# A change to a kernel

A Trainium2 kernel in Tile for eight cores. Each change is traced through the code before it is run; then its result is given, and at the end why.

## The reference

~~~python
import numpy as np
import jax
import jax.numpy as jnp
def _softmax(x, axis=-1):
    return jax.nn.softmax(x, axis=axis)
def _gelu(x):
    return jax.nn.gelu(x, approximate=True)
def _silu(x):
    return jax.nn.silu(x)
def _sigmoid(x):
    return jax.nn.sigmoid(x)
def _layernorm(x, axis=-1, eps=1e-05):
    m = jnp.mean(x, axis=axis, keepdims=True)
    v = jnp.var(x, axis=axis, keepdims=True)
    return (x - m) / jnp.sqrt(v + eps)
def _scatter_add(tgt, idx, src, axis=0):
    return tgt.at[idx].add(src)
def _segment_sum(src, seg, n):
    return jax.ops.segment_sum(src, seg, n)
kernel_name = 'mk_flamingo_gated_d1_seqx_r8_20ba4e'
def setup_float32(seed: int=0):
    np.random.seed(seed)
    _w = jnp.asarray
    def _rec_inputs():
        import jax
        import jax.numpy as jnp
        _rk = jax.random.key(0)
        x = -0.0003929 + 0.9999 * jax.random.normal(jax.random.fold_in(_rk, 1), (1, 1024, 128), jnp.float32)
        _lenS = 1024 - jax.random.randint(jax.random.fold_in(_rk, 7), (1,), 0, max(1, 1024 // 4) + 1, jnp.int32)
        _lenS2 = 6404 - jax.random.randint(jax.random.fold_in(_rk, 8), (1,), 0, max(1, 6404 // 4) + 1, jnp.int32)
        _ctx_768P = jax.random.normal(jax.random.fold_in(_rk, 11), (1, 16, 96), jnp.float32)
        _ctx_768c = jax.random.dirichlet(jax.random.fold_in(_rk, 511), 0.3 * jnp.ones((16,), jnp.float32), (1, 6404))
        _ctx_768t = jnp.einsum('bsk,bkd->bsd', _ctx_768c, _ctx_768P)
        _ctx_768t = _ctx_768t * jax.lax.rsqrt(jnp.mean(jnp.square(_ctx_768t)) + 1e-12) * 0.953939
        ctx_768 = -7.36909e-05 + 0.999899 * (_ctx_768t + 0.3 * jax.random.normal(jax.random.fold_in(_rk, 611), (1, 6404, 96), jnp.float32))
        _g = jax.random.normal(jax.random.fold_in(_rk, 9001), (2, 1), jnp.float32)
        _g = jnp.sign(_g) * jnp.maximum(jnp.abs(_g), 1.0) + (_g == 0) * 1.0
        g_xattn = _g[0]
        g_ffn = _g[1]
        return (x, ctx_768, g_xattn, g_ffn)
    x, ctx_768, g_xattn, g_ffn = _rec_inputs()
    def _L0_xattn_setup():
        import jax, jax.numpy as jnp
        import numpy as np
        IMG_DIM, TXT_DIM, HID = (128, 96, 128)
        B, LQ, LK = (8, 256, 256)
        key = jax.random.key(0)
        ks = jax.random.split(key, 8)
        s_img = 1.0 / np.sqrt(IMG_DIM)
        s_txt = 1.0 / np.sqrt(TXT_DIM)
        return {'image_features': jax.random.normal(ks[0], (B, LQ, IMG_DIM), jnp.float32), 'text_features': jax.random.normal(ks[1], (B, LK, TXT_DIM), jnp.float32), 'Wq': jax.random.uniform(ks[2], (IMG_DIM, HID), jnp.float32, -s_img, s_img), 'bq': jax.random.uniform(ks[3], (HID,), jnp.float32, -s_img, s_img), 'Wk': jax.random.uniform(ks[4], (TXT_DIM, HID), jnp.float32, -s_txt, s_txt), 'bk': jax.random.uniform(ks[5], (HID,), jnp.float32, -s_txt, s_txt), 'Wv': jax.random.uniform(ks[6], (TXT_DIM, HID), jnp.float32, -s_txt, s_txt), 'bv': jax.random.uniform(ks[7], (HID,), jnp.float32, -s_txt, s_txt)}
    _L0_xattn_all = _L0_xattn_setup()
    _L0_xattn_in = {k: v for k, v in _L0_xattn_all.items() if k in ('Wq', 'bq', 'Wk', 'bk', 'Wv', 'bv')}
    del _L0_xattn_all
    def _L0_ffn_setup():
        import jax, jax.numpy as jnp
        import numpy as np
        B, S, D = (4, 256, 128)
        EXP = 4
        H = EXP * D
        E = 8
        TOP_K = 2
        key = jax.random.key(0)
        ks = jax.random.split(key, 8)
        scale1 = 1.0 / np.sqrt(D)
        scale2 = 1.0 / np.sqrt(H)
        x = jax.random.normal(ks[0], (B, S, D), dtype=jnp.float32)
        W1 = jax.random.uniform(ks[1], (E, D, H), jnp.float32, -scale1, scale1)
        b1 = jax.random.uniform(ks[2], (E, H), jnp.float32, -scale1, scale1)
        W2 = jax.random.uniform(ks[3], (E, H, D), jnp.float32, -scale2, scale2)
        b2 = jax.random.uniform(ks[4], (E, D), jnp.float32, -scale2, scale2)
        Wr = jax.random.uniform(ks[5], (D, E), jnp.float32, -scale1, scale1)
        br = jax.random.uniform(ks[6], (E,), jnp.float32, -scale1, scale1)
        return {'input_emb': x, 'W1': W1, 'b1': b1, 'W2': W2, 'b2': b2, 'Wr': Wr, 'br': br}
    _L0_ffn_all = _L0_ffn_setup()
    _L0_ffn_in = {k: v for k, v in _L0_ffn_all.items() if k in ('W1', 'b1', 'W2', 'b2', 'Wr', 'br')}
    del _L0_ffn_all
    return {'x': x, 'ctx_768': ctx_768, 'g_xattn': g_xattn, 'g_ffn': g_ffn, 'L0_xattn_Wq': _L0_xattn_in['Wq'], 'L0_xattn_bq': _L0_xattn_in['bq'], 'L0_xattn_Wk': _L0_xattn_in['Wk'], 'L0_xattn_bk': _L0_xattn_in['bk'], 'L0_xattn_Wv': _L0_xattn_in['Wv'], 'L0_xattn_bv': _L0_xattn_in['bv'], 'L0_ffn_W1': _L0_ffn_in['W1'], 'L0_ffn_b1': _L0_ffn_in['b1'], 'L0_ffn_W2': _L0_ffn_in['W2'], 'L0_ffn_b2': _L0_ffn_in['b2'], 'L0_ffn_Wr': _L0_ffn_in['Wr'], 'L0_ffn_br': _L0_ffn_in['br']}
def reference_float32(x, ctx_768, g_xattn, g_ffn, L0_xattn_Wq, L0_xattn_bq, L0_xattn_Wk, L0_xattn_bk, L0_xattn_Wv, L0_xattn_bv, L0_ffn_W1, L0_ffn_b1, L0_ffn_W2, L0_ffn_b2, L0_ffn_Wr, L0_ffn_br):
    import jax
    import jax.numpy as jnp
    def _L0_xattn_ref(image_features, text_features, Wq, bq, Wk, bk, Wv, bv):
        import jax, jax.numpy as jnp
        import numpy as np
        IMG_DIM, TXT_DIM, HID = (128, 96, 128)
        B, LQ, LK = (8, 256, 256)
        query = jnp.einsum('bqi,ih->bqh', image_features, Wq) + bq
        key = jnp.einsum('bkt,th->bkh', text_features, Wk) + bk
        value = jnp.einsum('bkt,th->bkh', text_features, Wv) + bv
        scale = 1.0 / jnp.sqrt(jnp.asarray(HID, query.dtype))
        scores = jnp.einsum('bqh,bkh->bqk', query, key) * scale
        weights = jax.nn.softmax(scores, axis=-1)
        attended = jnp.einsum('bqk,bkh->bqh', weights, value)
        return attended
    def _L0_ffn_ref(input_emb, W1, b1, W2, b2, Wr, br):
        import jax, jax.numpy as jnp
        import numpy as np
        B, S, D = (4, 256, 128)
        EXP = 4
        H = EXP * D
        E = 8
        TOP_K = 2
        logits = jnp.einsum('bsd,de->bse', input_emb, Wr) + br
        route_w = jax.nn.softmax(logits, axis=-1)
        _, topk_idx = jax.lax.top_k(route_w, TOP_K)
        mask = jax.nn.one_hot(topk_idx, E, dtype=route_w.dtype).sum(-2)
        routed = route_w * mask
        routed = routed / routed.sum(axis=-1, keepdims=True)
        h = jax.nn.relu(jnp.einsum('bsd,edh->ebsh', input_emb, W1) + b1[:, None, None, :])
        expert_out = jnp.einsum('ebsh,ehd->ebsd', h, W2) + b2[:, None, None, :]
        return jnp.einsum('bse,ebsd->bsd', routed, expert_out)
    x = x + jnp.tanh(g_xattn[0]) * _L0_xattn_ref(_layernorm(x, axis=-1), ctx_768, L0_xattn_Wq, L0_xattn_bq, L0_xattn_Wk, L0_xattn_bk, L0_xattn_Wv, L0_xattn_bv)
    x = x + jnp.tanh(g_ffn[0]) * _L0_ffn_ref(_layernorm(x, axis=-1), L0_ffn_W1, L0_ffn_b1, L0_ffn_W2, L0_ffn_b2, L0_ffn_Wr, L0_ffn_br)
    return x
_drawn_inputs = setup_float32
def setup_float32(seed=0):
    import zlib
    import numpy as np
    out = dict(_drawn_inputs(seed))
    spreads = {}
    factors = {'L0_xattn_bq': 8.0, 'L0_xattn_bk': 8.0, 'L0_ffn_b1': 4.13, 'L0_ffn_b2': 3.433}
    for name, (base, spread) in spreads.items():
        noise = np.random.default_rng([zlib.crc32(name.encode()), seed]).standard_normal(out[name].shape)
        drawn = base * np.exp(spread * noise) if base else spread * noise
        out[name] = jnp.asarray(drawn.astype(out[name].dtype))
    for name, factor in factors.items():
        out[name] = (out[name] * factor).astype(out[name].dtype)
    return out
def setup_inputs():
    return {k: jnp.asarray(v).astype(jnp.bfloat16) for k, v in setup_float32(0).items()}
def reference(**inputs):
    out = reference_float32(**{k: v.astype(jnp.float32) for k, v in inputs.items()})
    return jax.tree.map(lambda v: v.astype(jnp.bfloat16), out)
~~~

## The kernel

This version passes the check below.

~~~python
from concourse import mybir
from concourse.masks import make_identity
F32 = mybir.dt.float32
BF16 = mybir.dt.bfloat16
ACT = mybir.ActivationFunctionType
ALU = mybir.AluOpType
AX = mybir.AxisListType
ET = mybir.EngineType
def input_shard_spec():
    return {"x": (None, ("core_a", "core_b", "hbm"), None)}
def kernel(tc, ins, outs):
    nc = tc.nc
    x, ctx = ins["x"], ins["ctx_768"]
    out = outs[0]
    D, T, E, H = 128, 96, 8, 512
    sizes = [4, 8, 8, 8, 8, 8, 4, 3]
    G = len(sizes)
    first = [sum(sizes[:g]) for g in range(G)]
    scale = 128.0 ** -0.5
    act, dve, pe, pool, sp = nc.scalar, nc.vector, nc.tensor, nc.gpsimd, nc.sync
    with tc.sbuf_pool(name="sb", bufs=1) as sb, tc.psum_pool(name="P", bufs=1) as P:
        cnt = [0]
        def bank(b, shape, dt, n="t"):
            cnt[0] += 1
            nm = "%s_%d" % (n, cnt[0])
            return P.tile(shape, dt, offset=2048 * b, name=nm, tag=nm)
        def S(shape, dt, n):
            return sb.tile(shape, dt, name=n, tag=n)
        with tc.manual_schedule(engines={ET.PE, ET.Activation, ET.DVE, ET.Pool, ET.SP}):
            x_bf = S([128, D], BF16, "x_bf")
            wq = S([128, 128], BF16, "wq")
            wk = S([96, 128], BF16, "wk")
            bq = S([128, 1], BF16, "bq")
            wv = S([97, 129], BF16, "wv")
            gg = S([128, 2], BF16, "gg")
            w1 = S([128, E, H], BF16, "w1")
            w2 = S([128, E, 4 * 128], BF16, "w2")
            c_view = ctx[0, 0:6400, :].rearrange("(p n) d -> p (n d)", p=128)
            c_nat = []
            def load_ctx(g):
                n0, n1 = first[g], min(50, first[g] + sizes[g])
                t = S([128, (n1 - n0) * T], BF16, "c_nat%d" % g)
                sp.dma_start(out=t[:], in_=c_view[:, n0 * T:n1 * T])
                c_nat.append(t)
            act.preload_act_table_set("natural_log_exp_and_others")
            sp.dma_start(out=x_bf[:], in_=x[0])
            sp.dma_start(out=wq[:], in_=ins["L0_xattn_Wq"][:, :])
            sp.dma_start(out=wk[:], in_=ins["L0_xattn_Wk"][:, :])
            load_ctx(0)
            for g in range(1, G):
                load_ctx(g)
            sp.dma_start(out=wv[0:96, 0:128], in_=ins["L0_xattn_Wv"][:, :])
            sp.dma_start(out=wv[96:97, 0:128], in_=ins["L0_xattn_bv"].rearrange("(o d) -> o d", o=1))
            sp.dma_start(out=gg[:, 0:1], in_=ins["g_xattn"].rearrange("(o d) -> o d", o=1).to_broadcast((128, 1)))
            sp.dma_start(out=gg[:, 1:2], in_=ins["g_ffn"].rearrange("(o d) -> o d", o=1).to_broadcast((128, 1)))
            for h in range(2):
                e = slice(4 * h, 4 * h + 4)
                sp.dma_start(out=w1[:, e, :], in_=ins["L0_ffn_W1"][e].rearrange("e d h -> d e h"))
            for h in range(2):
                e = slice(4 * h, 4 * h + 4)
                sp.dma_start(out=w2[:, e, :], in_=ins["L0_ffn_W2"][e].rearrange("e (p c) d -> p e (c d)", c=4))
            warm = S([128, 512], BF16, "warm")
            dve.memset(warm[:], 0.0)
            pool.dma_start(out=bq[:], in_=ins["L0_xattn_bq"].rearrange("(p o) -> p o", o=1))
            id_b = S([128, 128], BF16, "id_b")
            make_identity(nc, id_b[:])
            c_aug = [S([128, n, T + 1], BF16, "c_aug%d" % g) for g, n in enumerate(sizes)]
            pool.memset(c_aug[G - 1][:, 2, :], 0.0)
            pool.memset(c_aug[G - 1][0:4, 2, T:T + 1], 1.0)
            pool.dma_start(out=c_aug[G - 1][0:4, 2, 0:T], in_=ctx[0, 6400:6404, :])
            wr = S([128, 8], BF16, "wr")
            pool.dma_start(out=wr[:], in_=ins["L0_ffn_Wr"][:, :])
            br = S([128, 8], BF16, "br")
            pool.dma_start(out=br[:], in_=ins["L0_ffn_br"].rearrange("(o d) -> o d", o=1).to_broadcast((128, 8)))
            b1 = S([128, H], BF16, "b1")
            dve.memset(b1[:], 0.0)
            pool.dma_start(out=b1[0:8, :], in_=ins["L0_ffn_b1"][:, :])
            b2 = S([128, 128], BF16, "b2")
            dve.memset(b2[:], 0.0)
            pool.dma_start(out=b2[0:8, :], in_=ins["L0_ffn_b2"][:, :])
            eps = S([128, 1], F32, "eps")
            dve.memset(eps[:], 1e-5)
            mean_w = S([128, 128], F32, "mean_w")
            dve.memset(mean_w[:], 1.0 / 128)
            dve.memset(wv[:, 128:129], 0.0)
            dve.memset(wv[96:97, 128:129], 1.0)
            for g in range(G):
                n = min(sizes[g], 50 - first[g])
                dve.memset(c_aug[g][:, 0:n, T:T + 1], 1.0)
            def warmup(b, k, n=512):
                t = bank(b, [128, 512], F32, "warm")
                for _ in range(k):
                    pe.matmul(t[:, 0:n], warm[:, 0:128], warm[:, 0:n], start=True, stop=True)
            def ln_stats(src, tag):
                st = S([128, 6], F32, "st" + tag)
                dve.bn_stats(st[:], src)
                mv = S([128, 2], F32, "mv" + tag)
                dve.bn_aggr(mv[:], st[:])
                rs = S([128, 1], F32, "rs" + tag)
                act.activation(rs[:], mv[:, 1:2], ACT.Ln, bias=eps[:])
                act.activation(rs[:], rs[:], ACT.Exp, scale=-0.5)
                return mv, rs
            ctxT = [S([96, n * 128], BF16, "ctxT%d" % g) for g, n in enumerate(sizes)]
            tp = {}
            def transp(g, part=slice(0, 8)):
                if g not in tp:
                    tp[g] = bank((0, 1, 7)[g % 3], [96, 8, 128], BF16, "pt")
                p = tp[g]
                for n in range(sizes[g])[part]:
                    src = c_aug[G - 1][:, 2, 0:T] if first[g] + n == 50 else c_nat[g][:, n * T:(n + 1) * T]
                    pe.transpose(p[:, n, :], src, id_b[:])
                return p[:, 0:sizes[g], :].rearrange("p n k -> p (n k)")
            mv1, rs1 = ln_stats(x_bf[:], "1")
            xn = S([128, D], BF16, "xn")
            dve.tensor_scalar(xn[:], x_bf[:], mv1[:, 0:1], rs1[:], op0=ALU.subtract, op1=ALU.mult)
            warmup(2, 5)
            pw = bank(4, [128, 128], BF16)
            pe.transpose(pw[:], wq[:], id_b[:])
            wqT = S([128, 128], BF16, "wqT")
            act.copy(wqT[:], pw[:])
            warmup(2, 1)
            pw2 = bank(5, [128, 96], BF16)
            pe.transpose(pw2[:], wk[:], id_b[0:96, 0:96])
            wkT = S([128, 96], BF16, "wkT")
            act.copy(wkT[:], pw2[:])
            t0 = transp(0)
            pa = bank(4, [128, 96], F32)
            pe.matmul(pa[:], wqT[:], wkT[:], start=True, stop=True)
            am = S([128, 96], BF16, "am")
            act.activation(am[:], pa[:], ACT.Copy, scale=scale)
            px = bank(6, [128, 128], BF16)
            pe.transpose(px[:], xn[:], id_b[:])
            xnT = S([128, 128], BF16, "xnT")
            dve.tensor_copy(xnT[:], px[:])
            pc = bank(5, [96, 1], F32)
            pe.matmul(pc[:], wkT[:], bq[:], start=True, stop=True)
            cb = S([96, 1], F32, "cb")
            act.activation(cb[:], pc[:], ACT.Copy, scale=scale)
            act.copy(ctxT[0][:], t0)
            t1 = transp(1, slice(0, 4))
            pq = bank(6, [96, 128], F32)
            pe.matmul(pq[:], am[:], xnT[:], start=True, stop=True)
            qp = S([96, 128], BF16, "qp")
            dve.tensor_scalar(qp[:], pq[:], cb[:], None, op0=ALU.add)
            transp(1, slice(4, 8))
            dve.tensor_copy(ctxT[1][:], t1)
            for g in range(G):
                n = min(sizes[g], 50 - first[g])
                pool.tensor_copy(c_aug[g][:, 0:n, 0:T], c_nat[g][:].rearrange("p (n d) -> p n d", d=T))
            o = bank(6, [97, 128], F32, "o")
            pts = [S([128, n, 128], BF16, "pts%d" % g) for g, n in enumerate(sizes)]
            def pv(g):
                for n in range(sizes[g]):
                    pe.matmul(o[:], c_aug[g][:, n, :], pts[g][:, n, :], start=(g == 0 and n == 0), stop=(g == G - 1 and n == sizes[g] - 1))
            th = S([128, 2], F32, "th")
            def scores(g):
                ps = bank(2 + 2 * (g % 2), [128, 8, 128], F32, "ps")
                for n in range(sizes[g]):
                    pe.matmul(ps[:, n, :], ctxT[g][:, n * 128:(n + 1) * 128], qp[:], start=True, stop=True)
                act.activation(pts[g][:], ps[:, 0:sizes[g], :], ACT.Exp)
            for g in range(G):
                if g < G - 1:
                    scores(g)
                if g + 2 < G:
                    t = transp(g + 2)
                    dve.tensor_copy(ctxT[g + 2][:], t)
                if g == G - 2:
                    scores(G - 1)
                if g:
                    pv(g - 1)
                if g == 3:
                    act.activation(th[:], gg[:], ACT.Exp, scale=2.0)
                    dve.tensor_scalar(th[:], th[:], 1.0, None, op0=ALU.add)
                    dve.reciprocal(th[:], th[:])
                    dve.tensor_scalar(th[:], th[:], -2.0, 1.0, op0=ALU.mult, op1=ALU.add)
                    dve.tensor_scalar(wv[:, 0:128], wv[:, 0:128], th[0:97, 0:1], None, op0=ALU.mult)
                    wr_f = S([128, 8], F32, "wr_f")
                    dve.tensor_copy(wr_f[:], wr[:])
                    br_f = S([128, 8], F32, "br_f")
                    dve.tensor_copy(br_f[:], br[:])
                    id_f = S([128, 128], F32, "id_f")
                    dve.tensor_copy(id_f[:], id_b[:])
                if g == 5:
                    pm = bank(7, [128, 8], F32)
                    pe.matmul(pm[:], mean_w[:], wr_f[:], start=True, stop=True)
                    wr_c = S([128, 8], F32, "wr_c")
                    dve.tensor_sub(wr_c[:], wr_f[:], pm[:])
            pv(G - 1)
            yb = [None] * 8
            hb = [None] * 8
            hbank = [2, 3, 4, 5, 0, 1, 2, 3]
            ybank = [7, 6]
            def prefill_y(e):
                yb[e] = bank(ybank[e % 2], [128, 128], F32, "y")
                pe.matmul(yb[e][:], id_b[:, e:e + 1].to_broadcast((128, 128)), b2[:], start=True, stop=False)
            def prefill_h(e):
                hb[e] = bank(hbank[e], [128, 4, 128], F32, "h")
                for c in range(4):
                    pe.matmul(hb[e][:, c, :], b1[:, c::4], id_b[:, e:e + 1].to_broadcast((128, 128)), start=(c == 0), stop=False)
            oT = S([97, 128], BF16, "oT")
            dve.tensor_copy(oT[:], o[:])
            prefill_h(4)
            prefill_h(5)
            pat = bank(7, [128, 129], F32)
            pe.matmul(pat[:], oT[:], wv[:], start=True, stop=True)
            rc = S([128, 1], F32, "rc")
            dve.reciprocal(rc[:], pat[:, 128:129])
            x2 = S([128, D], F32, "x2")
            dve.scalar_tensor_tensor(x2[:], pat[:, 0:128], rc[:], x_bf[:], op0=ALU.mult, op1=ALU.add)
            prefill_h(0)
            prefill_h(1)
            px2 = bank(6, [128, 128], F32)
            pe.transpose(px2[:], x2[:], id_f[:])
            x2T = S([128, 128], F32, "x2T")
            mv2, rs2 = ln_stats(x2[:], "2")
            act.copy(x2T[:], px2[:])
            xn2 = S([128, D], BF16, "xn2")
            dve.tensor_scalar(xn2[:], x2[:], mv2[:, 0:1], rs2[:], op0=ALU.subtract, op1=ALU.mult)
            prefill_h(2)
            prefill_h(3)
            plg = bank(6, [128, 8], F32)
            pe.matmul(plg[:], x2T[:], wr_c[:], start=True, stop=True)
            px3 = bank(7, [128, 128], BF16)
            pe.transpose(px3[:], xn2[:], id_b[:])
            xT = S([128, 128], BF16, "xT")
            dve.tensor_copy(xT[:], px3[:])
            lgs = S([128, 8], F32, "lgs")
            dve.scalar_tensor_tensor(lgs[:], plg[:], rs2[:], br_f[:], op0=ALU.mult, op1=ALU.add)
            top = S([128, 8], F32, "top")
            dve.max(top[:], lgs[:])
            lgm = S([128, 8], F32, "lgm")
            dve.tensor_scalar(lgm[:], lgs[:], top[:, 0:1], None, op0=ALU.subtract)
            hs = [S([128, 4, 128], BF16, "hs%d" % e) for e in range(E)]
            def l1(e):
                pre = True
                if e >= 6:
                    prefill_h(e)
                for c in range(4):
                    pe.matmul(hb[e][:, c, :], w1[:, e, c::4], xT[:], start=not pre, stop=(c == 3 or not pre))
            def relu(e, eng, c=slice(0, 4)):
                if eng is act:
                    act.activation(hs[e][:, c, :], hb[e][:, c, :], ACT.Relu)
                else:
                    dve.tensor_scalar(hs[e][:, c, :], hb[e][:, c, :], 0.0, None, op0=ALU.max)
            rt = S([128, 8], F32, "rt")
            sm = S([128, 1], F32, "sm")
            y = S([128, D], F32, "y")
            yo = S([128, D], BF16, "yo")
            def l2(e):
                prefill_y(e)
                for c in range(4):
                    pe.matmul(yb[e][:], hs[e][:, c, :], w2[:, e, c * 128:(c + 1) * 128], start=False, stop=(c == 3))
            def comb(e):
                dve.scalar_tensor_tensor(yo[:] if e == E - 1 else y[:], yb[e][:], rt[:, e:e + 1], x2[:] if e == 0 else y[:], op0=ALU.mult, op1=ALU.add)
            l1(0)
            relu(0, act)
            act.activation(lgm[:], lgm[:], ACT.Exp)
            l1(1)
            relu(1, dve)
            dve.scalar_tensor_tensor(rt[:], lgs[:], top[:, 1:2], lgm[:], op0=ALU.is_ge, op1=ALU.mult, accum_out=sm[:])
            dve.reciprocal(sm[:], sm[:])
            dve.tensor_scalar(rt[:], rt[:], sm[:], th[:, 1:2], op0=ALU.mult, op1=ALU.mult)
            l1(2)
            relu(2, act)
            l2(0)
            l1(3)
            relu(3, act)
            comb(0)
            for e in range(4, 8):
                l2(e - 3)
                l1(e)
                relu(e, act)
                comb(e - 3)
            for e in range(5, 8):
                l2(e)
                comb(e)
        every = sb.tile([128, 8, 128], BF16, name="every")
        with tc.collective(replica_groups=[list(range(8))], shared_outs=[every[:]], sems=1) as cc:
            (recv,) = cc.sems
            inc = cc.remote_dma_broadcast_einops(every[:], yo[:], remote_sem=recv, repeat="R p f -> S p R f")
            cc.wait_inc(recv, inc, acquire=[every[:]])
        sp.dma_start(out=out[0].rearrange("(r p) d -> p r d", p=128), in_=every[:])
~~~

## The check

Each version is built for the chip and then run in the instruction-level simulator with its race detector on. The run must end, and the outputs must be finite and agree with the reference within bounds. A version can fail by a data race, a semaphore race, a deadlock, NaN or inf, wrong values, a read of memory that it has not written, or a refusal by the build. The simulator fills memory that was never written with NaN and refuses most reads of bytes that still belong to an earlier tile. Tile gives a tile its slot at its first write; tiles of one tag take their slots in the order in which the code first writes them, while other ready work may be reordered; a deadlock over slots is found when the kernel is built.

## Change 1, to the kernel above

~~~diff
--- before.py
+++ after.py
@@ -31,7 +31,7 @@
             wq = S([128, 128], BF16, "wq")
             wk = S([96, 128], BF16, "wk")
             bq = S([128, 1], BF16, "bq")
-            wv = S([97, 129], BF16, "wv")
+            wv = S([98, 129], BF16, "wv")
             gg = S([128, 2], BF16, "gg")
             w1 = S([128, E, H], BF16, "w1")
             w2 = S([128, E, 4 * 128], BF16, "w2")
@@ -64,9 +64,9 @@
             pool.dma_start(out=bq[:], in_=ins["L0_xattn_bq"].rearrange("(p o) -> p o", o=1))
             id_b = S([128, 128], BF16, "id_b")
             make_identity(nc, id_b[:])
-            c_aug = [S([128, n, T + 1], BF16, "c_aug%d" % g) for g, n in enumerate(sizes)]
+            c_aug = [S([128, n, T + 2], BF16, "c_aug%d" % g) for g, n in enumerate(sizes)]
             pool.memset(c_aug[G - 1][:, 2, :], 0.0)
-            pool.memset(c_aug[G - 1][0:4, 2, T:T + 1], 1.0)
+            pool.memset(c_aug[G - 1][0:4, 2, T:T + 2], 1.0)
             pool.dma_start(out=c_aug[G - 1][0:4, 2, 0:T], in_=ctx[0, 6400:6404, :])
             wr = S([128, 8], BF16, "wr")
             pool.dma_start(out=wr[:], in_=ins["L0_ffn_Wr"][:, :])
@@ -83,10 +83,14 @@
             mean_w = S([128, 128], F32, "mean_w")
             dve.memset(mean_w[:], 1.0 / 128)
             dve.memset(wv[:, 128:129], 0.0)
-            dve.memset(wv[96:97, 128:129], 1.0)
+            dve.memset(wv[96:98, 0:128], 0.0)
+            dve.memset(wv[96:98, 128:129], 1.0)
+            dve.memset(wv[96:97, 128:129], 0.0)
+            thv = S([98, 1], F32, "thv")
+            dve.memset(thv[:], 1.0)
             for g in range(G):
                 n = min(sizes[g], 50 - first[g])
-                dve.memset(c_aug[g][:, 0:n, T:T + 1], 1.0)
+                dve.memset(c_aug[g][:, 0:n, T:T + 2], 1.0)
             def warmup(b, k, n=512):
                 t = bank(b, [128, 512], F32, "warm")
                 for _ in range(k):
@@ -147,7 +151,7 @@
             for g in range(G):
                 n = min(sizes[g], 50 - first[g])
                 pool.tensor_copy(c_aug[g][:, 0:n, 0:T], c_nat[g][:].rearrange("p (n d) -> p n d", d=T))
-            o = bank(6, [97, 128], F32, "o")
+            o = bank(6, [98, 128], F32, "o")
             pts = [S([128, n, 128], BF16, "pts%d" % g) for g, n in enumerate(sizes)]
             def pv(g):
                 for n in range(sizes[g]):
@@ -173,7 +177,7 @@
                     dve.tensor_scalar(th[:], th[:], 1.0, None, op0=ALU.add)
                     dve.reciprocal(th[:], th[:])
                     dve.tensor_scalar(th[:], th[:], -2.0, 1.0, op0=ALU.mult, op1=ALU.add)
-                    dve.tensor_scalar(wv[:, 0:128], wv[:, 0:128], th[0:97, 0:1], None, op0=ALU.mult)
+                    dve.tensor_copy(thv[0:97], th[0:97, 0:1])
                     wr_f = S([128, 8], F32, "wr_f")
                     dve.tensor_copy(wr_f[:], wr[:])
                     br_f = S([128, 8], F32, "br_f")
@@ -197,8 +201,8 @@
                 hb[e] = bank(hbank[e], [128, 4, 128], F32, "h")
                 for c in range(4):
                     pe.matmul(hb[e][:, c, :], b1[:, c::4], id_b[:, e:e + 1].to_broadcast((128, 128)), start=(c == 0), stop=False)
-            oT = S([97, 128], BF16, "oT")
-            dve.tensor_copy(oT[:], o[:])
+            oT = S([98, 128], BF16, "oT")
+            dve.tensor_scalar(oT[:], o[:], thv[:], None, op0=ALU.mult)
             prefill_h(4)
             prefill_h(5)
             pat = bank(7, [128, 129], F32)
@@ -277,6 +281,6 @@
         every = sb.tile([128, 8, 128], BF16, name="every")
         with tc.collective(replica_groups=[list(range(8))], shared_outs=[every[:]], sems=1) as cc:
             (recv,) = cc.sems
-            inc = cc.remote_dma_broadcast_einops(every[:], yo[:], remote_sem=recv, repeat="R p f -> S p R f")
+            inc = cc.remote_dma_broadcast_einops(every[:], yo[:], remote_sem=recv, repeat="R (a b) f -> S (R a) b f", sizes={"a": 16})
             cc.wait_inc(recv, inc, acquire=[every[:]])
-        sp.dma_start(out=out[0].rearrange("(r p) d -> p r d", p=128), in_=every[:])
+        sp.dma_start(out=out[0].rearrange("(p b) d -> p b d", b=8), in_=every[:])
~~~

### Trace

1. The diff, in order.
 - `wv` goes from [97,129] to [98,129].
 - Each `c_aug[g]` goes from `T + 1` = 97 to `T + 2` = 98 columns. The Pool memset of the tail block widens to `T:T+2`.
 - The single ones memset in `wv` becomes three DVE memsets: rows 96:98 columns 0:128 to 0, rows 96:98 column 128 to 1, row 96 column 128 to 0. A new `thv` [98,1] F32 is set to 1.
 - The per-group ones memset widens to `T:T+2`.
 - PSUM `o` in bank 6 becomes [98,128].
 - The in-place scaling of `wv` by `th` becomes a copy into `thv[0:97]`.
 - `oT` becomes [98,128] and is made by a `tensor_scalar` multiply with `thv`.
 - The broadcast pattern becomes `R (a b) f -> S (R a) b f` with a = 16, and the output view becomes `(p b) d -> p b d` with b = 8.

2. Intended algebra. `o` rows 0..95 hold the weighted sums of context. Rows 96 and 97 both hold the softmax sum s. `thv` is tanh(g) in rows 0..96 and 1 in row 97. So `oT` row 96 is tanh·s and row 97 is s. `pat[:, 0:128]` should be tanh·(context·Wv + s·bv), which needs bv in `wv` row 96 and zeros in row 97. `pat[:, 128]` should be s, which needs column 128 to be 0 except for 1 in row 97.

3. Column 128 of `wv`. The memset of `wv[:, 128:129]` gives 0 in all 98 rows, then `wv[96:98, 128:129]` gives 1 in rows 96 and 97, then `wv[96:97, 128:129]` returns row 96 to 0. All three are on DVE and overlap, so Tile orders them as write after write. The final column is 0 in rows 0..96 and 1 in row 97, as required. The start partition is 0 or 96 each time.

4. Columns 0:128 of `wv`. Who writes row 96, and in what order? Program order first has `sp.dma_start(out=wv[0:96, 0:128], ...)`, then `sp.dma_start(out=wv[96:97, 0:128], in_=ins["L0_xattn_bv"]...)`. Both stand in the SP block, above `warm`. The new line `dve.memset(wv[96:98, 0:128], 0.0)` stands much later, after `mean_w`. It overlaps the bias DMA in row 96 for all 128 columns. Tile tracks write after write on that tile, so the memset waits until the DMA has landed. This removes any race, and it also fixes the result: row 96 ends as 128 zeros.

5. Does any later line put bv back? `L0_xattn_bv` is named only once in the kernel, in that DMA. After the memset, `wv` is touched only by the column 128 memsets and by the read in `pe.matmul(pat[:], oT[:], wv[:], ...)`. The old scaling of `wv` is gone and would not restore it either. Therefore `pat[:, 0:128]` = tanh·(context·Wv), and the term tanh·s·bv is missing.

6. Size of the loss. bv is uniform within ±1/sqrt(96) = ±0.102, rms about 0.059. The reference adds it in full to every attended row, because the softmax weights sum to 1. `g_xattn` is held to |g| ≥ 1, so |tanh| is at least 0.76. `x2` is then off by about 0.045 to 0.059 rms per column, up to 0.1, the same vector for all 1024 rows. x itself has rms near 1, so this is about 5 percent. It also shifts the second layernorm and the router logits, so some tokens whose second and third experts are close change expert. That is well above bf16 rounding of 0.4 percent. The exact bound of the check is not printed.

7. `thv`. `dve.memset(thv[:], 1.0)` writes 98 rows and `tensor_copy(thv[0:97], th[0:97, 0:1])` replaces rows 0..96 at g = 3, long before `oT`. Row 97 keeps 1. The scalar operand [98,1] starts at partition 0, as does `o`. One PSUM tensor input with a pointer scalar in SBUF and an SBUF output is legal for VectorE.

8. `c_aug` and `pv`. For g = 0, n = 4: columns 96 and 97 get ones, and Pool copies columns 0:96. For g = 7, `min(3, 50-48)` = 2, so blocks 0 and 1 get ones from DVE. Block 2 is zeroed in all 98 columns, then rows 0:4 get ones in columns 96:98, and the DMA fills columns 0:96. Every byte read by the matmul is written. The output is [98,128] F32, 512 bytes per partition, inside bank 6. The new partition lies in the same fourth quadrant as partition 96, and the first matmul has `start`. Growth is 102 bytes per partition in `c_aug`; no space sum is needed.

9. The gather. Source row p = 8a + b of rank R goes to partition 16R + a, block b. The output view places partition p', block b at row 8p' + b = 128R + 8a + b. This is the right row. For R = 7, a = 15, b = 7: partition 127, row 1023. All 128 partitions and 8 blocks of `every` are filled by the eight ranks, 16 partitions each, so the index mapping has no gap.

10. Is the source pattern safe? `yo` viewed as a, b, f has b stepping whole partitions in a dim that is not the leading one. The Trainium skill's DMA page, under its rules for kernel authors, warns that such an SBUF-side pattern builds and runs but takes the partition from dim 0 only. Whether `remote_dma_broadcast_einops` splits the pattern into legal pieces, or refuses it, is not in the printed lines. This stays a possible second fault: a refusal, or misplaced data. The received count `inc` comes from the call itself, so the wait follows whatever is issued.

11. Weighing. The erased bias row is certain on every schedule, since the ordering of DMA then memset is enforced. It raises no error and gives finite numbers. The partition-splitting broadcast is uncertain, and a build refusal there would come earlier. The forecast is finite output that misses the value bias through `dve.memset(wv[96:98, 0:128], 0.0)`, so wrong values.

Verdict before the run: it gives wrong values (chance of passing: 6 in 100).

### Result

The version gave wrong values.

~~~text
AssertionError: relative error 6.001445e-02 > 2e-2
assert 0.06001445480796233 < 0.02
~~~

## Trying a fix

Steps 4 and 5 found this fault: `dve.memset(wv[96:98, 0:128], 0.0)` runs after the `L0_xattn_bv` DMA and leaves row 96 zero. The relative error 6.001445e-02 against 2e-2 matches step 6's estimate of about 5 percent. The memset has to precede that DMA.

~~~diff
--- before.py
+++ after.py
@@ -51,4 +51,5 @@
                 load_ctx(g)
             sp.dma_start(out=wv[0:96, 0:128], in_=ins["L0_xattn_Wv"][:, :])
+            dve.memset(wv[96:98, 0:128], 0.0)
             sp.dma_start(out=wv[96:97, 0:128], in_=ins["L0_xattn_bv"].rearrange("(o d) -> o d", o=1))
             sp.dma_start(out=gg[:, 0:1], in_=ins["g_xattn"].rearrange("(o d) -> o d", o=1).to_broadcast((128, 1)))
@@ -84,5 +85,4 @@
             dve.memset(mean_w[:], 1.0 / 128)
             dve.memset(wv[:, 128:129], 0.0)
-            dve.memset(wv[96:98, 0:128], 0.0)
             dve.memset(wv[96:98, 128:129], 1.0)
             dve.memset(wv[96:97, 128:129], 0.0)
~~~

Tile now makes the bias DMA wait for the memset, so row 96 ends as bv and row 97 as zeros, with the memset still starting at partition 96. No tile grows, and the memset waits for nothing, so no cycle arises. The remaining risk is a second error inside the 6 percent; rows misplaced by the new broadcast would likely have shown a far larger one. Chance of passing: 93 in 100.

The patched version passed the check.

The pass confirms that the order of memset and bias load was the fault and that 0.060 hid no second error above 2e-2. The patch is a cure that keeps both sum columns, `thv` and the new gather. On SP the bias load and the loads behind it now follow a DVE memset. The patched version was not run on a chip.

## Why change 1 failed

The code decides this: the last writer of row 96 wins. An overlap of two writes is ordered as a write after a write, so the one that stands later in the program stays. In the passing kernel only column 128 of `wv` was memset after the loads, and no DMA writes that column. A chip would lose the bias too, because the program itself orders the erasure last (not run).

The trace in hindsight. Steps 4 and 5 decided it: the enforced order of load and memset, and the absence of any later load. Step 6's size estimate holds. So do the recounts: 51 blocks add 102 bytes per partition to `c_aug`, and the gather maps to row 128R + 8a + b. Step 10 rested on the unseen lowering of `remote_dma_broadcast_einops`. The patched version keeps that `(a b)` pattern, so the build accepts it and the simulator's values are right. What the transfer does on a chip is not settled by that pass.

To carry over. When a change adds a write whose range also covers loaded data that is still to be read, check that the write stands before the load or leaves that data out of its range. Overlapping writes that are ordered the wrong way lose data without a race report.
